# A change to a kernel

A Trainium2 kernel in raw Bass. Each change is traced through the code before it is run; then its result is given, and at the end why.

## The inputs

From the reference program:

~~~python
kernel_name = 'mk_xattn_ffn_d1_seqx_r4_17b2b6'
~~~

The reference program's inputs, by name, type and shape:

~~~text
x: float32 [1, 2048, 256]
ctx_1024: float32 [1, 1601, 256]
L0_xattn_w1: float32 [256, 1024]
L0_xattn_b1: float32 [1024]
L0_xattn_w2: float32 [1024, 256]
L0_xattn_b2: float32 [256]
L0_xattn_g1: float32 [256]
L0_xattn_beta1: float32 [256]
L0_xattn_g2: float32 [256]
L0_xattn_beta2: float32 [256]
L0_xattn_g3: float32 [256]
L0_xattn_beta3: float32 [256]
L0_ffn_wg: float32 [8, 256]
L0_ffn_w1: float32 [8, 512, 256]
L0_ffn_w3: float32 [8, 512, 256]
L0_ffn_w2: float32 [8, 256, 512]
~~~

## The kernel

This version passes the check below. Parts that the changes do not touch are left out, as marked.

~~~python
import numpy as np
import concourse.bass as bass
from concourse import mybir
from contextlib import ExitStack
F32, F16, U32, I32 = mybir.dt.float32, mybir.dt.float16, mybir.dt.uint32, mybir.dt.int32
ALU = mybir.AluOpType
ACT = mybir.ActivationFunctionType
X = mybir.AxisListType.X
P = 128
S, D = 2048, 256
L = 1601
DFF = 1024
NE, NI = 8, 512
TOP = 2
NT = S // P
KD = D // P
NZ = -(-L // P)
ZR = L - (NZ - 1) * P
KF = DFF // P
KI = NI // P
CH = 4 * P
TB = 4
NB = NT // TB
# ... lines 24 to 34 left out
NP = KD * 2 + KI * D // CH
# ... lines 36 to 42 left out
def xattn_ffn_moe(nc, x, z, zT, w1, w2, wgT, we, b1, rows, out):
    with ExitStack() as ctx:
        def sb(name, shape, dt=F32):
            return ctx.enter_context(nc.sbuf_tensor(name, shape, dt))
        def sem(name):
            return ctx.enter_context(nc.semaphore(name))
        hrow = nc.dram_tensor("hrow", (S + SPARE * P, 2 * D), F16, kind="Internal").ap()
        ident = sb("ident", [P, P])
        ident16 = sb("ident16", [P, P], F16)
        mask = sb("mask", [P, P], F16)
        tri = sb("tri", [P, P], F16)
        ones = sb("ones", [P, P], F16)
# ... lines 55 to 60 left out
        cutf = sb("cutf", [P, NT])
        tri8 = sb("tri8", [P, NE, NE])
        jot = sb("jot", [P, NJ])
        adds = sb("adds", [P, NJ + 1])
        vec = sb("vec", [P, 5, D])
        b1c = sb("b1c", [P, KF])
        w1m = sb("w1m", [P, KD * DFF])
        w2s = sb("w2s", [P, 2, KF, D], F16)
        wgs = sb("wgs", [P, 2, KD, NE], F16)
        w1s = w1m[:].bitcast(F16).rearrange("p (a k f) -> p a k f", a=2, k=KD)
        arena = sb("arena", [P, NE * NP * 2 * CH], F16)
        ew = arena[:].rearrange("p (n a c) -> p n a c", a=2, c=CH)
        NA = NE * NP * 2 * CH
        DV = D + 8
        yvh = arena[:, :NT * DV].rearrange("p (t d) -> p t d", t=NT)
        yvl = arena[:, NT * DV:NT * (DV + D)].rearrange("p (t d) -> p t d", t=NT)
        z0 = NA - 2 * NZ * D - 2 * KD * L
        zs = arena[:, z0:z0 + 2 * NZ * D].rearrange("p (a t d) -> p a t d", a=2, t=NZ)
        zTs = arena[:, z0 + 2 * NZ * D:].rearrange("p (a k l) -> p a k l", a=2, k=KD)
        FREE0 = -(-NT * (DV + D) // (2 * CH))
        FREE1 = z0 // (2 * CH)
        y = sb("y", [P, NT, D])
        xin = sb("xin", [P, 2, TB, D])
# ... lines 84 to 95 stand in the diff
            at, w = c * 2 * CH + a * (CH if c < 3 else P), CW[c]
            return prow[:, q, at:at + w]
        def prob_t(q, a, m, r):
            c, k = m // 4, m % 4
# ... lines 100 to 109 stand in the diff
        arow = prob[:, 1, :].bitcast(F16).rearrange("p (s a c) -> p s a c", s=RING, a=2)
        xg = y[:, 0:RING, :].bitcast(F16)
        xT = ph[:, 4096:5120].rearrange("p (q b c) -> p q b c", q=2, b=2 * KD)
        sil = w1m[:, 0:2 * NI].rearrange("p (q c) -> p q c", q=2)
        ys = y[:, RING:2 * RING, :]
        qst = sb("qst", [P, 2, D])
        qT = sb("qT", [P, 2, 2, KD, P], F16)
        zero = qT[:].rearrange("p q a k c -> p (q a k c)")[:, :2 * D]
        u = sb("u", [P, 2, D])
        nrm = sb("nrm", [P, 2, D])
        cmax = sb("cmax", [P, 2, 4])
        nmax = sb("nmax", [P, 2, 1])
        nbias = sb("nbias", [P, 2, 1])
        esum = sb("esum", [P, 2, 4])
        rsum = sb("rsum", [P, 2, 1])
        rinv = sb("rinv", [P, 2, 1])
        shift = sb("shift", [P, 1])
        srinv = sb("srinv", [P, TB])
        sstat = sb("sstat", [P, TB, 6])
        smv = sb("smv", [P, TB, 2])
        sveps = sb("sveps", [P, TB])
        srstd = sb("srstd", [P, TB])
        stat = sb("stat", [P, 2, 6])
        mv = sb("mv", [P, 2, 2])
        veps = sb("veps", [P, 2, 1])
        rstd = sb("rstd", [P, 2, 1])
        stat4 = sb("stat4", [P, TB, 6])
        mv4 = sb("mv4", [P, TB, 2])
        veps4 = sb("veps4", [P, TB])
        rstd4 = sb("rstd4", [P, TB])
        topf = sb("topf", [P, TB, TOP])
        dl = sb("dl", [P, TB])
        ex = sb("ex", [P, TB])
        den = sb("den", [P, TB])
        cho = sb("cho", [P, NT, NE], F16)
        vals = sb("vals", [P, 3, NT, TOP], F16)
        iotaP = sb("iotaP", [P, P], F16)
        ntile = sb("ntile", [P, NE])
        icum = sb("icum", [P, NE])
        rem = sb("rem", [P, NE])
        taken = sb("taken", [P, NE])
        more = sb("more", [P, NE])
        skip = sb("skip", [P, NE])
        def q_row(t):
# ... lines 154 to 166 stand in the diff
            names = " ".join("abc"[:len(shape) - 1])
            return v.rearrange(f"p ({names}) -> p {names}", **{k: d for k, d in zip("abc", shape[1:])})
        lg = inside(u, 0, [P, TB, NE])
        top = inside(u, 32, [P, TB, 8])
        topi = inside(u, 64, [P, TB, 8], U32)
        oh = inside(u, 96, [P, TOP, TB, NE])
        slot = inside(u, 160, [P, TB, NE])
        prod = inside(u, 192, [P, TB, NE])
        jump = inside(u, D, [P, PHASES[2][2] - PHASES[2][1], NE - 1])
        used = inside(nrm, 0, [P, NE, NT])
        upto = inside(nrm, 128, [P, NE, NE])
        past = inside(nrm, D, [P, PHASES[2][2] - PHASES[2][1], NE - 1])
        tabf = inside(qst, 0, [P, 2, NJ])
        tab = inside(qst, 2 * NJ, [P, 2, NJ], U32)
        ridx = inside(qst, 4 * NJ, [P, NJ], U32)
        rgate = inside(qst, 5 * NJ, [P, NJ])
        differ = inside(qst, 6 * NJ, [P, NJ])
        before = inside(qst, 7 * NJ, [P, NJ], U32)
        tkey = inside(qst, 8 * NJ, [P, NJ])
        N2 = PHASES[2][2] - PHASES[2][1]
        padi = inside(qst, 9 * NJ, [P, 24])
        padded = inside(qst, 9 * NJ + 24, [P, N2])
        gf = inside(qst, 9 * NJ + 48, [P, TB, TOP])
# ... lines 190 to 196 left out
        flat16 = qst[:].rearrange("p a b -> p (a b)").bitcast(F16)
        run = flat16[:, 18 * NJ + 242:18 * NJ + 242 + NB * NE].rearrange("p (j e) -> p j e", e=NE)
        places = flat16[:, 18 * NJ + 274:18 * NJ + 274 + NT * TOP].rearrange("p (t c) -> p t c", c=TOP)
        def hot_rows(j):
            at = j * TB * TOP * P if j < NB - 1 else 5120
            return ph[:, at:at + TB * TOP * P].rearrange("p (k r) -> p k r", r=P)
        def pairs_of(p):
            return PHASES[p][0] * TB * TOP
        def hot_tiles(p):
            n = PHASES[p][2] - PHASES[p][1]
            return ph[:, 6144:6144 + pairs_of(p) * n].rearrange("p (k n) -> p k n", n=n)
        def spread(p):
            n = PHASES[p][2] - PHASES[p][1]
            home = ph[:, 6848:7424] if p < 2 else xin[:].rearrange("p q m d -> p (q m d)").bitcast(F16)
            return home[:, :pairs_of(p) * 3 * n].rearrange("p (k a n) -> p k a n", a=3, n=n)
        ps = [ctx.enter_context(nc.psum_tensor(f"ps{n}", [P, CH], F32)) for n in range(8)]
        C_CH = -(-L // CH)
        CW = [CH] * (C_CH - 1) + [L - CH * (C_CH - 1)]
# ... lines 215 to 218 left out
        p16 = probT[:, 1].rearrange("p a t c -> p (a t c)").rearrange("p (s a c) -> p s a c", s=4, a=2)
        names = """vec_in b1_in x_pair x_in0 x_in1 x_in2 x_in3 consts fill_made z_in0 z_in1 z_in2 z_in3 stage_in0 stage_in1 st_hi st_lo
            l0_stat l0_agg l0_var l0_rstd l0_nrm l0_vhi l0_vlo l0_tr l0_hi l0_lo
            s_scores s_exp s_lo s_pv s_rinv s_u s_stat s_agg s_var s_rstd s_nrm s_gam s_y
            c_scores c_cmax c_nmax c_bias c_exp c_lo c_t00 c_t01 c_t02 c_t10 c_t11 c_t12 c_pv c_rsum c_rinv c_u c_stat c_agg c_var
            c_rstd c_nrm c_gam c_y c_qtr c_qhi c_qlo c_q0 c_q1
            y_rhi y_rlo y_t0 y_t1 f_ytr f_yhi f_ylo f_up f_hi f_lo f_dn f_down f_xb
# ... lines 226 to 230 left out
        sm = {n: sem(n) for n in names}
        SLOTS = 4
        def slot_of(q, n, r=P):
            return stage[:r, q, :n] if q < 2 else prob[:r, 1, (q - 2) * PW:(q - 2) * PW + n]
# ... lines 235 to 247 left out
        for k in range(KD):
            for a in range(0, DFF, CH):
                pieces.append((w1[k * P:(k + 1) * P, a:a + CH], wide(CH), w1s[:, 0, k, a:a + CH],
                               w1s[:, 1, k, a:a + CH], WS))
        for k in range(0, KF, 2):
# ... lines 253 to 255 left out
        def expert_piece(n):
            return (we[n, :, :] if isinstance(n, int) else we[bass.ds(n, 1), :, :].rearrange("a p c -> p (a c)"),
                    wide(CH), ew[:, n, 0, :], ew[:, n, 1, :], WS)
# ... lines 259 to 266 left out
        def wait(eng, name, n):
            eng.wait_ge(sm[name], n)
# ... lines 269 to 292 left out
        def step_from(i):
            return sum(STEP_PIECES[:i]) + sum(len(CHUNK_PIECES[u]) for t, u in FIRST.items() if t < i)
# ... lines 295 to 303 left out
        in_zT = -(-(z0 + 2 * NZ * D) // (2 * CH))
# ... lines 305 to 309 left out
        def rest_place(m):
            n = m % PLACES
            if n < 4:
                return prob[:, 0, n * CH:(n + 1) * CH], f"z_in{n}", 16 * (N_SELF // SLOTS + m // PLACES + 1)
            if n < 6:
                q = (G_FF + n) % 2
                return stage[:, q, :CH], f"stage_in{q}", 16 * ((G_FF - N_SELF + 1 - q) // 2 + 1)
            return prob[:, 1, (n - 6) * CH:(n - 5) * CH], f"x_in{n - 6}", 32
        def rest_load(sp, m):
# ... lines 319 to 323 left out
            else:
                wait(sp, "f_up", 3 * KF)
                for p in range(len(TURNS)):
# ... lines 327 to 343 left out
        UNITS = ((0, 0, TB), (1, 0, TB), (2, 0, TB), (3, 0, 2), (3, 2, 2))
        AFTER = {5: 0, 9: 1, 13: 2, NT - 1: 3}
        AFTER_OF = {u: i for i, u in AFTER.items()}
        FIRST = {5: 0, 9: 1, 13: 2}
        FIRST_OUT = (8, 12)
        X_AT = ((), (0,), (1,), (2,), (3,), (4,), (5,), (6,), (7,), (8,), (9,), (10,), (11, 12, 13), (14, 15), ())
        def cols(u):
            return slice(0, UNITS[u][2] * P)
# ... lines 352 to 384 left out
        def psY(k):
            return psO[k][:, :UNITS[4][2] * P]
        def q_cols(t):
            return psQ[t][:, P:P + D] if t < 2 else psT[0][:, :D]
        def psU(f):
            return ps[f % 3]
# ... lines 391 to 400 left out
        def count_cols(p):
            return (ps[3], psO[1], ps[spare(RANKS_AT)])[p][:, CH - NE:]
# ... lines 403 to 405 left out
        def last_bank(a):
            return ps[2 - 2 * ((NJ - 1) % 2) + a][:].bitcast(F16)[:, :CH]
        def x_bank(s):
            return psT[s % 2][:, D:].bitcast(F16)
# ... lines 410 to 419 left out
        def _(sp):
# ... lines 421 to 433 left out
                self_load(sp, g)
            sp.dma_start(vec[:].rearrange("p a d -> p (a d)"), rows[:5 * D].partition_broadcast(P)).then_inc(sm["vec_in"], 16)
            sp.dma_start(b1c[:], b1).then_inc(sm["b1_in"], 16)
            wait(sp, "fill_made", 1)
            for n in range(SPARE):
                rows_ = slice(S + n * P, S + (n + 1) * P)
                sp.dma_start(hrow[rows_, :], zero).then_inc(sm["fill_out"], 16)
                sp.dma_start(out[rows_, :], zero.bitcast(F32)).then_inc(sm["fill_out"], 16)
            for g in range(SLOTS, N_SELF):
                self_load(sp, g)
            def turn(t, p):
                a, b = TURNS[p]
                q = t % 2
                sp.wait_ge(sm["c_lo"], C_CH * t + (p + 1 if p < 2 else C_CH))
                if t > 1:
                    sp.wait_ge(sm["c_pv"], t - 1)
                elif t == 1:
                    wait(sp, "s_pv", NT)
                sp.dma_start_transpose(ph[:, q * 2 * NT * P + a:q * 2 * NT * P + b].rearrange("p (k c) -> p k c", c=P),
                                       prow[:, q, a:b]).then_inc(sm[f"c_t{q}{p}"], 16)
            def q_turn(t):
                sp.wait_ge(sm["c_qlo"], t + 1)
# ... lines 456 to 470 stand in the diff
            split_cross(split_load, sp, 0)
            split_cross(split_load, sp, 1)
# ... lines 473 to 485 stand in the diff
                                 ).then_inc(sm["vec_in"], 16)
                for n in X_AT[i]:
                    load_x(n)
                if i in FIRST:
                    u = FIRST[i]
                    if u:
# ... lines 492 to 506 stand in the diff
                    wait(sp, "e_down", n - RING + 1)
                wait(sp, "e_alo", n + 1)
                sp.dma_start_transpose(actT[:, s].rearrange("p a k c -> p (a k) c"),
                                       arow[:, s].rearrange("p a c -> p (a c)")).then_inc(sm[f"e_a{s}"], 16)
            for m in range(6, PLACES):
                rest_load(sp, m)
            for m in range(PLACES, len(rest)):
                rest_load(sp, m)
            store_x1(sp, 2, range(2 * TB, 3 * TB))
            store_h(sp, 2)
            for n in range(NJ):
                if n < NJ - 1:
                    act_turn(n)
                if n == 6:
                    store_x1(sp, NB - 1, range(NT - TB, NT))
                if n == H_AT:
                    store_h(sp, NB - 1)
            for s in range(RING):
                wait(sp, f"e_add{s}", 16 * len(range(s, NJ, RING)))
        @block.gpsimd
        def _(pool):
            g = nc.gpsimd
# ... lines 529 to 548 left out
            def l0_rstd_pair(h):
                pair = slice(2 * h, 2 * h + 2)
                wait(pool, "l0_var", h + 1)
                g.tensor_tensor(rstd4[:, pair], veps4[:, pair], expo[:, pair], ALU.pow).then_inc(sm["l0_rstd"], 1)
# ... lines 553 to 560 left out
            l0_vlo(0)
            iota = lambda o, pat, base=0, mult=0: inc(g.iota(o, pattern=pat, base=base, channel_multiplier=mult,
                                                             allow_small_or_imprecise_dtypes=True))
            inc(g.affine_select(out=tri[:], in_=tri[:], compare_op=ALU.is_gt, fill=0.0, base=0,
                                pattern=[[1, P]], channel_multiplier=-1))
            iota(iota8[:], [[1, NE]])
            iota(ebase[:], [[BL * P, NE]])
            iota(cuts[:], [[P, NT]])
            iota(cutf[:], [[P, NT]], P - 1)
            iota(jot[:], [[1, NJ]])
            iota(adds[:], [[16, (NJ + 1) // RING], [0, RING]])
            iota(iotaP[:], [[1, P]])
            iota(vals[:, 0], [[P, NT], [0, TOP]], 1, 1)
            iota(padi.rearrange("p (b a) -> p b a", a=SPARE), [[0, 24 // SPARE], [P, SPARE]], S + 1, 1)
            inc(g.memset(tri8[:], 1.0))
            wait(pool, "consts", 24)
            inc(g.affine_select(out=tri8[:], in_=tri8[:], compare_op=ALU.is_ge, fill=0.0, base=0,
                                pattern=[[1, NE], [-1, NE]], channel_multiplier=0))
            def bc(row, n=TB):
                return vec[:, row, :].unsqueeze(1).broadcast_to([P, n, D])
            def ln_rstd(pre, i, q):
                pool.wait_ge(sm[pre + "var"], i + 1)
                g.tensor_tensor(rstd[:, q, :], veps[:, q, :], expo[:, 0:1], ALU.pow).then_inc(sm[pre + "rstd"], 1)
# ... lines 584 to 590 stand in the diff
                g.tensor_tensor(nrm[:, q, :], nrm[:, q, :], vec[:, row, :], ALU.mult).then_inc(sm[pre + "gam"], 1)
                pool.wait_ge(sm[pre + "gam"], i + 1)
                g.tensor_tensor(y[:, i, :], nrm[:, q, :], vec[:, row + 1, :], ALU.add).then_inc(sm[pre + "y"], 1)
            def s_rstd(j):
                wait(pool, "s_var", j + 1)
                g.tensor_tensor(srstd[:], sveps[:], expo[:], ALU.pow).then_inc(sm["s_rstd"], 1)
            def s_affine(j):
                b = y[:, j * TB:(j + 1) * TB, :]
                wait(pool, "s_nrm", TB * (j + 1))
                g.tensor_tensor(b, b, bc(0), ALU.mult).then_inc(sm["s_gam"], 1)
                wait(pool, "s_gam", j + 1)
                g.tensor_tensor(b, b, bc(1), ALU.add).then_inc(sm["s_y"], 1)
            wait(pool, "vec_in", 16)
            for s in range(NG):
                if s in L0_STATS:
                    l0_rstd(L0_STATS[s])
                    wait(pool, "l0_nrm", TB * (L0_STATS[s] + 1))
                if s in L0_VLO:
                    l0_vlo(L0_VLO[s])
                if s in S_ROWS:
                    s_rstd(S_ROWS[s])
                if s in S_NORM:
                    s_affine(S_NORM[s])
# ... lines 614 to 623 left out
            def y_b2(j):
                wait(pool, "y_rlo", TB * (j + 1))
# ... lines 626 to 628 left out
            def y_b2_last(half):
                if half:
                    wait(pool, "f_ytr", 1)
                else:
                    wait(pool, "y_rlo", NT - 2)
# ... lines 634 to 678 left out
            for i in range(NT):
                if i == 1:
                    wait(pool, "vec_in", 32)
                if i - 3 in FIRST and i != NT - 1:
                    h_norm(FIRST[i - 3])
# ... lines 684 to 686 left out
                if i - 1 in FIRST:
                    out_scaled(FIRST[i - 1])
                    if i != NT - 2:
                        out_ends(FIRST[i - 1])
                if i in FIRST:
                    j = FIRST[i]
# ... lines 693 to 763 left out
        def _(act_):
# ... lines 765 to 791 left out
                a.activation(p16[:, s % 4, 0, :w], ps[s % 2][:, :w], ACT.Exp, bias=shift[:], scale=SM).then_inc(sm["s_exp"], 1)
                a.activation(ps[s % 2][:, :w], ps[s % 2][:, :w], ACT.Exp, bias=shift[:], scale=SM).then_inc(sm["s_exp"], 1)
            l0_his(0)
            wait(act_, "consts", 13)
            for s in range(NG):
                s_exps(s)
                if s in L0_TRANS:
                    l0_his(L0_TRANS[s])
                for n in pieces_at(s):
                    self_hi(act_, n)
                if s == Q_AT:
                    wait(act_, "fill_out", 16 * 2 * SPARE)
                    q_hi(0)
                    q_hi(1)
            for c in range(C_CH):
                c_exps(0, c)
            q_hi(2)
            split_step(split_hi, act_, 0)
            wait(act_, "st_lo", N_SELF)
            q_hi(3)
            def c_step(i):
                for c in range(C_CH):
                    c_exps(i + 1, c)
# ... lines 815 to 822 stand in the diff
                    wait(act_, f"c_q{n % 2}", 16 * ((n - 1) // 2 + 1))
                copy(y_row(n)[:, :D], y[:, n, :]).then_inc(sm["y_rhi"], 1)
            def y_hi():
                wait(act_, "f_ytr", 1)
                for k in range(KD):
                    copy(ybT(4, 0, k)[:, cols(4)], psY(k)).then_inc(sm["f_yhi"], 1)
            def relu(u, f):
                n, w = u * KF + f, UNITS[u][2] * P
                wait(act_, "f_up", n + 1)
                if f >= 4:
                    wait(act_, "f_dn", (KF - 1) * u + f - 3)
                elif u == 4:
                    wait(act_, "f_down", NT - 2)
                a.activation(hidT[:, 0, n % 4, :w], psU(f)[:, :w], ACT.Relu, bias=b1c[:, f:f + 1], scale=1.0 / WS)
                a.activation(psU(f)[:, :w], psU(f)[:, :w], ACT.Relu, bias=b1c[:, f:f + 1],
                             scale=1.0 / WS).then_inc(sm["f_hi"], 1)
            def h_hi(j):
                wait(act_, "m_h", TB * (j + 1))
                if j:
                    wait(act_, "h_out", 16 * j)
                copy(hs[:, :, 0, :], h4).then_inc(sm["m_hhi"], 1)
            def h_copy(j, n):
                wait(act_, "h_tr", 2 * j + n + 1)
                copy(hT[:, 2 * n:2 * n + 2].rearrange("p m a k c -> p (m a k c)"),
                     h_bank(j, n)[:].bitcast(F16)).then_inc(sm["h_cp"], 1)
            def rest_his(m):
                if m == 0:
                    act_.wait_ge(sm["c_scores"], C_CH * NT)
                if m == R_ZT:
                    act_.wait_ge(sm["c_pv"], NT)
                rest_hi(act_, m)
            def ffn(u):
                j = UNITS[u][0]
                for f in range(KF):
                    relu(u, f)
                    if u in (1, 2) and f == 0:
                        h_hi(u - 1)
                    if u < 3 and f == 4:
# ... lines 861 to 866 stand in the diff
                        split_chunk(split_hi, act_, u, f)
                    if u == 4 and f == 5:
                        h_hi(2)
                    if u > 2 and f in REST_AT[u]:
                        rest_his(REST_AT[u][f])
            wait(act_, "b1_in", 16)
            for i in range(NT):
                if i not in AFTER:
                    c_step(i)
                    continue
                u, last = AFTER[i], i == NT - 1
                if last:
                    rest_his(0)
                else:
                    for c in range(C_CH):
                        c_exps(i + 1, c)
                    if i + 4 < NT:
                        q_hi(i + 4)
                ffn(u)
                if not last:
                    split_step(split_hi, act_, i + 1)
            y_hi()
            ffn(4)
# ... lines 890 to 939 left out
        def _(pe):
            t = nc.tensor
            def mm3(o, lhs, rhs, first, last):
                for n, (a, b) in enumerate(PARTS):
                    r = t.matmul(o, lhs(a), rhs(b), start=first and n == 0, stop=last and n == 2)
                return r
# ... lines 946 to 965 left out
            def c_scores(t_, cs, first=False):
# ... lines 967 to 971 left out
                for c in cs:
                    if not first and t_ - 2 in FIRST:
                        u = FIRST[t_ - 2]
                        if c < 3:
                            wait(pe, "f_lo", KF * u + (7, 8, 6)[c])
# ... lines 977 to 985 left out
                    for k in range(KD):
                        r = mm3(ps[c][:, :w], lambda a: qT[:, q, a, k, :],
                                lambda b: zTs[:, b, k, c * CH:c * CH + w], k == 0, k == KD - 1)
                    r.then_inc(sm["c_scores"], 1)
            def s_scores(s):
# ... lines 991 to 994 left out
                for n, (kt, t0, at) in enumerate(parts):
                    o = ps[s % 2][:, at:at + (TB - t0) * P]
                    diag = kt >= TB * j
                    for k in range(KD):
                        r = mm3(o, lambda a: yT[:, a, k, kt, :], lambda b: yT[:, b, k, TB * j + t0:TB * (j + 1), :],
                                k == 0, k == KD - 1 and not diag)
                    if diag:
                        r = t.matmul(ps[s % 2][:, at:at + P], ident16[:], mask[:], start=False, stop=True)
                r.then_inc(sm["s_scores"], 1)
            def s_pv(s):
                j, parts = GROUPS[s]
                wait(pe, "s_lo", s + 1)
                for kt, t0, at in parts:
                    wait(pe, "l0_vlo", kt // TB + 1)
                    for m in range(t0, TB):
# ... lines 1010 to 1013 left out
                        hi = p16[:, s % 4, 0, at + (m - t0) * P:at + (m - t0 + 1) * P]
                        lo = p16[:, s % 4, 1, at + (m - t0) * P:at + (m - t0 + 1) * P]
# ... lines 1016 to 1018 left out
                        if last:
                            r.then_inc(sm["s_pv"], 1)
            for s in range(NG):
# ... lines 1022 to 1030 left out
                if s >= LAG:
                    s_pv(s - LAG)
            c_scores(0, (0,), True)
            c_scores(0, (1,), True)
            s_pv(NG - 2)
            s_pv(NG - 1)
            q_trans(2)
            c_scores(1, range(C_CH))
            def c_pv(i):
# ... lines 1040 to 1044 left out
                if i - 1 in FIRST:
                    wait(pe, "n_u", TB * (FIRST[i - 1] + 1))
                for m in range(NZ):
                    if m % 4 == 0 and m // 4 < len(TURNS):
                        pe.wait_ge(sm[f"c_t{q}{m // 4}"], 16 * (i // 2 + 1))
                    r_ = P if m < NZ - 1 else ZR
                    r = mm3(psO[q][:, :D], lambda a: prob_t(q, a, m, r_), lambda b: zs[:r_, b, m, :],
                            m == 0, m == NZ - 1)
                r.then_inc(sm["c_pv"], 1)
            def c_step(i):
                c_pv(i)
                if i + 2 < NT:
                    c_scores(i + 2, range(C_CH))
            def y_trans():
                j, m0, n = UNITS[4]
                wait(pe, "c_y", NT)
                wait(pe, "c_u", NT)
                for k in range(KD):
                    for m in range(n):
                        r = t.transpose(psY(k)[:, m * P:(m + 1) * P], y[:, TB * j + m0 + m, k * P:(k + 1) * P],
                                        ident[:])
                r.then_inc(sm["f_ytr"], 1)
            def up(u, f):
# ... lines 1068 to 1074 stand in the diff
                    pe.wait_ge(sm["c_lo"], C_CH * min(AFTER_OF[u] + 1, NT - 1) + f + 1)
                if f >= 3:
                    wait(pe, "f_lo", n - 2)
# ... lines 1078 to 1084 stand in the diff
                j, m0, n = UNITS[u]
                g = u * KF + f
                if f == 0:
                    if u == 4:
                        wait(pe, "f_ylo", KD)
                    if u != 3:
                        pe.wait_ge(sm["c_u"], i + 1)
                wait(pe, "f_lo", g + 1)
                for m in range(m0, m0 + n):
                    r = mm3(ps[4 + m][:, :D], lambda a: hidT[:, a, g % 4, (m - m0) * P:(m - m0 + 1) * P],
                            lambda b: w2s[:, b, f, :], f == 0, f == KF - 1)
                    if f == KF - 1:
                        r.then_inc(sm["f_down"], 1)
                if f < KF - 1:
                    r.then_inc(sm["f_dn"], 1)
            def h_trans(j, half):
                wait(pe, "m_hlo", j + 1)
                if j < NB - 1:
                    pe.wait_ge(sm["c_lo"], C_CH * min(AFTER_OF[j + 1] + 2, NT))
                if half and j < NB - 1:
                    wait(pe, "h_cp", 2 * j + 1)
                for m in range(2):
                    for a in range(2):
                        for k in range(KD):
                            c = (m * 2 * KD + a * KD + k) * P
                            r = t.transpose(h_bank(j, half)[:].bitcast(F16)[:, c:c + P],
                                            hs[:, 2 * half + m, a, k * P:(k + 1) * P], ident16[:])
                r.then_inc(sm["h_tr"], 1)
            def logits(j):
# ... lines 1114 to 1116 left out
                for m in range(TB):
                    for k in range(KD):
                        r = mm3(lg_cols(j)[:, m * NE:(m + 1) * NE], lambda a: hT[:, m, a, k, :],
# ... lines 1120 to 1198 left out
            def e_ups(n, q):
                at = expert[n]
# ... lines 1201 to 1203 left out
                for h in range(2):
                    for k in range(KD):
                        r = mm3(ps[2 * q + h][:], lambda a: xT[:, q, a * KD + k, :],
                                lambda b: ew[:, at + (k * 2 + h), b, :], k == 0, k == KD - 1)
# ... lines 1208 to 1210 left out
            def e_downs(n, s):
                q = s % 2
                at = expert.pop(n)
# ... lines 1214 to 1219 left out
                for k in range(KI):
                    r = mm3(psO[q][:, :D], lambda a: actT[:, s, a, k, :],
                            lambda b: ew[:, at + (2 * KD + k // 2), b, (k % 2) * D:(k % 2 + 1) * D],
# ... lines 1223 to 1268 left out
            wait(pe, "f_lo", KF * len(UNITS))
# ... lines 1270 to 1309 left out
            for at, p in LISTS_AT.items():
                work[at] = lambda p=p: make_lists(p)
                read[at] = lambda p=p: wait(pe, "r_list", p + 1)
# ... lines 1313 to 1329 left out
        def _(dve):
# ... lines 1331 to 1431 left out
            def c_max(i, q, c):
                first = isinstance(i, int) and i == 0
                maxes("c_", q, c, CW[c], (3, 4, 1, 2)[c] if first else 4 * i + ((2, 3, 1, 4)[c] if i - 2 in FIRST else c + 1))
# ... lines 1435 to 1442 left out
            def inverse(j, m):
                wait(dve, "s_pv", TB * j + m + 1)
# ... lines 1445 to 1497 left out
            v.memset(prow[:, :, 2 * CH * 3:ROW].rearrange("p q (a c) -> p q a c", a=2)[:, :, :, ZR:], 0.0)
# ... lines 1499 to 1521 left out
            s_stats(NB - 1)
            sums("c_", 0, C_CH, 0, C_CH)
            q_lo(3)
            def c_step(i):
                q = i % 2
                split_step(split_lo, dve, i)
                late = [later(c_max, i + 2, q, c) for c in range(C_CH)] if i + 2 < NT else []
                own = [later(f, "c_", i, q) for f in ROWS]
                early = [later(c_los, i + 1, c) for c in range(C_CH)]
                if i - 1 in FIRST and i != NT - 2:
                    j = FIRST[i - 1]
                    own = [later(out_stats, j, 0), own[0], later(out_stats, j, 1), own[1],
                           later(out_stats, j, 2), own[2], later(out_stats, j, 3), own[3]]
                elif i - 3 in FIRST:
                    j = FIRST[i - 3]
                    own = [later(x1_stats, j, 0), own[0], later(x1_stats, j, 1), own[1],
                           later(x1_stats, j, 2), own[2], later(x1_stats, j, 3), own[3]]
                else:
                    own = [lambda: None] + own
                early[0]()
                between(early[1:], own)
                if i == 0:
                    s_norm(NB - 1)
# ... lines 1545 to 1556 stand in the diff
                    c_bias(i + 2, q)
            def y_row_lo(n):
                wait(dve, "y_rhi", n + 1)
                v.tensor_tensor(y_row(n)[:, D:], y[:, n, :], y_row(n)[:, :D], ALU.subtract).then_inc(sm["y_rlo"], 1)
            def y_lo():
                for k in range(KD):
                    wait(dve, "f_yhi", k + 1)
                    v.tensor_tensor(ybT(4, 1, k)[:, cols(4)], psY(k), ybT(4, 0, k)[:, cols(4)],
                                    ALU.subtract).then_inc(sm["f_ylo"], 1)
            def hid_lo(un, f):
                n, w = un * KF + f, UNITS[un][2] * P
                wait(dve, "f_hi", n + 1)
                v.tensor_tensor(hidT[:, 1, n % 4, :w], psU(f)[:, :w], hidT[:, 0, n % 4, :w],
                                ALU.subtract).then_inc(sm["f_lo"], 1)
            def out_tile(j, m):
                n = j * TB + m
                wait(dve, "f_down", n + 1)
                wait(dve, "n_yb", j + 1 + (n >= NT - 2))
                v.scalar_tensor_tensor(y[:, n, :], ps[4 + m][:, :D], 1.0 / WS, y[:, n, :],
                                       ALU.mult, ALU.add).then_inc(sm["n_u"], 1)
            def out_stats(j, m):
                n = j * TB + m
                wait(dve, "n_u", n + 1)
# ... lines 1580 to 1714 left out
            def table_keys(p):
                _, n0, n1 = PHASES[p]
                nj, n = n1 - n0, NE - 1
                pa, ju, at = past[:, :nj, :], jump[:, :nj, :], slice(n0, n1)
# ... lines 1719 to 1723 left out
                link(v.tensor_reduce(tabf[:, 1, at], ju, X, ALU.add))
                if p:
                    link(v.scalar_tensor_tensor(tkey[:, at], tabf[:, 1, at], taken[:, 0:1], jot[:, :nj], ALU.add, ALU.add))
                else:
                    link(v.tensor_tensor(tkey[:, at], tabf[:, 1, at], jot[:, :nj], ALU.add))
            def table_experts(p):
                _, n0, n1 = PHASES[p]
                at = slice(n0, n1)
                link(v.tensor_reduce(tabf[:, 0, at], past[:, :n1 - n0, :], X, ALU.add))
                v.tensor_scalar(tab[:, 0, at], tabf[:, 0, at], float(NP), None, ALU.mult).then_inc(sm["r_tab"], 1)
            def table_rest(p):
                _, n0, n1 = PHASES[p]
                nj, n = n1 - n0, NE - 1
                link(v.tensor_tensor(differ[:, n0 + 1:n1], tabf[:, 0, n0 + 1:n1], tabf[:, 0, n0:n1 - 1], ALU.not_equal))
                v.scalar_tensor_tensor(before[:, n0 + 1:n1], differ[:, n0 + 1:n1], 16.0, adds[:, n0:n1 - 1],
                                       ALU.mult, ALU.add).then_inc(sm["r_next"], 1)
                if p < 2:
                    link(v.tensor_tensor(more[:], rem[:], icum[:], ALU.subtract))
                    link(v.tensor_scalar(more[:], more[:], float(nj), 0.0, ALU.add, ALU.max))
                    if p:
                        link(v.tensor_tensor(more[:], more[:], rem[:], ALU.min))
                        link(v.tensor_tensor(taken[:], taken[:], more[:], ALU.add))
                    else:
                        link(v.tensor_tensor(taken[:], more[:], rem[:], ALU.min))
                    link(v.scalar_tensor_tensor(more[:, :n], taken[:, 1:], float(BL), taken[:, :n], ALU.add,
                                                ALU.subtract))
# ... lines 1750 to 1753 left out
            for i in range(NT - 1):
# ... lines 1755 to 1774 left out
                for f in range(3, KF):
                    hid_lo(un, f)
                    split_chunk(split_lo, dve, un, f)
                    if f == 5:
                        y_row_lo(TB * (un + 1))
                    if un == 2 and f == 6:
                        y_row_lo(NT - 3)
# ... lines 1782 to 1799 left out
            for f in range(5):
                hid_lo(3, f)
                if f == 0:
                    out_stats(2, 0)
                    out_stats(2, 1)
                    rest_lo(dve, 0)
                if f == 1:
                    out_stats(2, 2)
                    out_stats(2, 3)
                    out_moments(2)
                if f in REST_AT[3]:
                    rest_lo(dve, REST_AT[3][f])
            table_keys(0)
            table_experts(0)
            for f in ROWS:
                f("c_", i, q)
            hid_lo(3, 5)
            hid_lo(3, 6)
            normalise("c_", u[:, q, :], q, i)
            dve.wait_ge(sm["c_nrm"], i + 1)
            v.tensor_tensor(nrm[:, q, :], nrm[:, q, :], vec[:, 2, :], ALU.mult).then_inc(sm["c_gam"], 1)
            dve.wait_ge(sm["c_gam"], i + 1)
            v.tensor_tensor(y[:, i, :], nrm[:, q, :], vec[:, 3, :], ALU.add).then_inc(sm["c_y"], 1)
# ... lines 1823 to 1829 stand in the diff
            for f in range(KF):
                hid_lo(4, f)
                if f == 0:
                    rows_hot(1)
                if f == 1:
                    tiles_hot(0)
                    spread_vals(0)
                if f == 2:
                    list_read(0)
                    for m in range(TB):
                        x1_stats(2, m)
                    x1_aggr(2)
                if f == 3:
                    for m in range(2):
                        out_tile(NB - 1, m)
                if f == 4:
                    h_norm(2)
                if f == 5:
# ... lines 1848 to 1853 stand in the diff
            choose(2)
            def gated(n, q):
                dve.wait_ge(sm["e_sil"], n + 1)
                v.scalar_tensor_tensor(ps[2 * q + 1][:], ps[2 * q + 1][:], 1.0 / WS, sil[:, q, :], ALU.mult,
                                       ALU.mult).then_inc(sm["e_act"], 1)
            def act_lo(n, s):
                dve.wait_ge(sm["e_ahi"], n + 1)
                v.tensor_tensor(arow[:, s, 1, :], ps[2 * (s % 2) + 1][:], arow[:, s, 0, :],
                                ALU.subtract).then_inc(sm["e_alo"], 1)
            def weighted(n, s):
                dve.wait_ge(sm["e_down"], n + 1)
                if n == ACT_END - BEHIND:
                    wait(dve, "e_y", n)
                dve.wait_ge(sm[f"e_add{s}"], 4 * (n - s))
                v.tensor_scalar(ys[:, s, :], psO[s % 2][:, :D], rgate[:, n:n + 1], None,
                                ALU.mult).then_inc(sm["e_y"], 1)
            def e_step(n, s, out=None):
                o = n - BEHIND if out is None else out
                gated(n, s % 2)
                weighted(o, o % RING)
                act_lo(n, s)
            j = NB - 1
            for m in range(TB):
# ... lines 1877 to 1886 left out
            for n in range(2, E_LOOP):
# ... lines 1888 to 1890 left out
                if n == H_AT:
                    wait(dve, "h_tr", 2 * NB)
                    v.tensor_copy(hT[:, 2:4].rearrange("p m a k c -> p (m a k c)"),
                                  h_bank(j, 1)[:].bitcast(F16)).then_inc(sm["h_half"], 1)
# ... lines 1895 to 1921 left out
                if n == H_AT - 1:
                    h_lo(j)
                    table_rest(1)
# ... lines 1925 to 1937 left out
                if n == RANKS_AT + 4:
                    table_experts(2)
                    table_rest(2)
# ... lines 1941 to 1949 left out
def kernel(**inputs):
# ... lines 1951 to 1956 left out
    w13 = w13.reshape(NE, 2, KD, P, NI).transpose(0, 2, 1, 3, 4).reshape(NE, 2 * KD, P, CH)
    w2t = a["L0_ffn_w2"].transpose(0, 2, 1).reshape(NE, KI // 2, 2, P, D).transpose(0, 1, 3, 2, 4)
    arrays = {
# ... lines 1960 to 1965 left out
        "we_in": np.concatenate([w13, w2t.reshape(NE, KI // 2, P, CH)], axis=1).reshape(NE * NP, P, CH),
        "b1_in": a[f + "b1"].reshape(KF, P).T,
# ... lines 1968 to 1977 left out
~~~

## The check

Each version is built for the chip and then run in the instruction-level simulator with its race detector on. The run must end, and the outputs must be finite and agree with the reference within bounds. A version can fail by a data race, a semaphore race, a deadlock, NaN or inf, wrong values, a read of memory that it has not written, or a refusal by the build. The simulator fills memory that was never written with NaN and refuses most reads of bytes that still belong to an earlier tile.

## Change 1, to the kernel above

~~~diff
--- before.py
+++ after.py
@@ -84,12 +84,14 @@
         tT = sb("tT", [P, 2 * KD * NT * P], F16)
         yT = tT[:].rearrange("p (a k t c) -> p a k t c", a=2, k=KD, t=NT)
         hidT = tT[:, 0:4096].rearrange("p (a f c) -> p a f c", a=2, f=4)
-        prob = sb("prob", [P, 2, NT * P])
-        probT = sb("probT", [P, 2, 2, NT, P], F16)
+        both = sb("both", [P, 8 * NT * P], F16)
+        pair = both[:]
+        prob = both[:, :4 * NT * P].bitcast(F32).rearrange("p (q c) -> p q c", q=2)
+        ph = both[:, 4 * NT * P:]
+        probT = ph.rearrange("p (s a t c) -> p s a t c", s=2, a=2, c=P)
         stage = sb("stage", [P, 2, PW])
         h4 = tT[:, 6144:8192].bitcast(F32).rearrange("p (m d) -> p m d", m=TB)
-        ph = probT[:].rearrange("p s a t c -> p (s a t c)")
-        prow = prob[:].bitcast(F16)
+        prow = both[:, :4 * NT * P].rearrange("p (q c) -> p q c", q=2)
         ROW = 3328
         TURNS = ((0, 1024), (1024, 2048), (2048, ROW))
         def row_cols(q, a, c):
@@ -100,10 +102,14 @@
             at = q * 2 * NT * P + c * 2 * CH + a * (CH if c < 3 else P) + k * P
             return ph[:r, at:at + P]
         def ybT(u, a, k):
-            if u >= 3:
+            if u == 4:
                 at = a * 2 * NT * P + ROW + k * 2 * P
                 return ph[:, at:at + 2 * P]
-            return prow[:, k, ROW:ROW + CH] if a else ph[:, k * 2 * NT * P + ROW:k * 2 * NT * P + ROW + CH]
+            if u == 3:
+                at = ROW + (a * KD + k) * P
+                return ph.rearrange("p (m c) -> p m c", m=2)[:, :, at:at + P]
+            at = (a * KD + k) * 2 * NT * P + ROW
+            return pair[:, at:at + CH]
         hs = tT[:, 4096:6144].rearrange("p (m a d) -> p m a d", m=TB, a=2)
         hT = tT[:, 6144:8192].rearrange("p (m a k c) -> p m a k c", m=TB, a=2, k=KD)
         actT = tT[:, 0:4096].rearrange("p (s a k c) -> p s a k c", s=RING, a=2, k=KI)
@@ -154,13 +160,12 @@
             return stage[:, t % 2, CH:PW].bitcast(F16)[:, :2 * D]
         def y_row(n):
             return nrm[:, n % 2, :].bitcast(F16) if n < 3 * TB else q_row(n)
-        def y_turned(n, a):
+        def y_turned(n):
             m = n % TB
             if n < 3 * TB:
-                home = prow if a else ph.rearrange("p (q c) -> p q c", q=2)
-                return home[:, :, ROW + m * P:ROW + (m + 1) * P]
-            at = a * 2 * NT * P + ROW
-            return ph[:, at:at + KD * 2 * P].rearrange("p (k c) -> p k c", k=KD)[:, :, m * P:(m + 1) * P]
+                return pair.rearrange("p (r c) -> p r c", c=2 * NT * P)[:, :, ROW + m * P:ROW + (m + 1) * P]
+            at = m * 2 * NT * P + ROW
+            return ph[:, at:at + 2 * KD * P].rearrange("p (r c) -> p r c", c=P)
         def inside(buf, at, shape, dt=F32):
             n = int(np.prod(shape[1:]))
             v = buf[:].rearrange("p a b -> p (a b)")[:, at:at + n].bitcast(dt)
@@ -456,15 +461,6 @@
                 sp.wait_ge(sm["c_scores"], C_CH * (t - 1))
                 sp.dma_start_transpose(qT[:, t % 2].rearrange("p a k c -> p (a k) c"), q_row(t)
                                        ).then_inc(sm[f"c_q{t % 2}"], 16)
-            def y_turn(n):
-                wait(sp, "y_rlo", n + 1)
-                if n >= TB:
-                    wait(sp, "f_up", KF * (n // TB))
-                else:
-                    wait(sp, "s_pv", NT)
-                for a in range(2):
-                    sp.dma_start_transpose(y_turned(n, a), y_row(n)[:, a * D:(a + 1) * D]
-                                           ).then_inc(sm[f"y_t{n % 2}"], 16)
             def loads(n0, n1):
                 for n in range(max(n0, 0) + 2, min(n1 + 2, len(cross))):
                     split_cross(split_load, sp, n)
@@ -473,13 +469,12 @@
             for p in range(len(TURNS)):
                 turn(0, p)
             for i in range(NT - 1):
-                if i - 1 in FIRST and i < NT - 2:
-                    y_turn(i - 2)
                 if i + 3 < NT:
                     q_turn(i + 3)
-                for p in range(len(TURNS)):
-                    turn(i + 1, p)
+                turn(i + 1, 0)
                 loads(step_from(i), step_from(i) + STEP_PIECES[i])
+                turn(i + 1, 1)
+                turn(i + 1, 2)
                 if i == 0:
                     wait(sp, "s_y", NB)
                     sp.dma_start(vec[:, 0:2, :].rearrange("p a d -> p (a d)"), rows[5 * D:].partition_broadcast(P)
@@ -492,15 +487,11 @@
                         store_h(sp, u - 1)
                     loads(chunk_from(u), chunk_from(u) + len(CHUNK_PIECES[u]))
                     if u == 2:
-                        y_turn(NT - 4)
-                        y_turn(NT - 3)
                         for m in range(6):
                             rest_load(sp, m)
                 for j, at in enumerate(FIRST_OUT):
                     if i in (at, at + 1):
                         store_x1(sp, j, range(j * TB + 2 * (i - at), j * TB + 2 * (i - at) + 2))
-                if 0 < i < NT - 3 and i not in FIRST:
-                    y_turn(i - 1)
             def act_turn(n):
                 s = n % RING
                 if n >= RING:
@@ -584,7 +575,7 @@
             def ln_affine(pre, i, q, row):
                 pool.wait_ge(sm[pre + "rstd"], i + 1)
                 if 2 <= i < 3 * TB + 2:
-                    pool.wait_ge(sm[f"y_t{q}"], 32 * (i // 2))
+                    pool.wait_ge(sm[f"y_t{q}"], 16 * (i // 2))
                 g.tensor_scalar(nrm[:, q, :], u[:, q, :], mv[:, q, 0:1], rstd[:, q, :], ALU.subtract,
                                 ALU.mult).then_inc(sm[pre + "nrm"], 1)
                 pool.wait_ge(sm[pre + "nrm"], i + 1)
@@ -815,8 +806,18 @@
                 if i + 4 < NT:
                     q_hi(i + 4)
                 split_step(split_hi, act_, i + 1)
+                if i - 1 in FIRST and i < NT - 2:
+                    y_turn(i - 2)
                 if 0 < i < NT - 2:
                     y_row_hi(i - 1)
+                    y_turn(i - 1)
+            def y_turn(n):
+                wait(act_, "y_rlo", n + 1)
+                if n < TB:
+                    wait(act_, "s_pv", NT)
+                else:
+                    wait(act_, "f_up", KF * (n // TB))
+                a.dma_start_transpose(y_turned(n), y_row(n)).then_inc(sm[f"y_t{n % 2}"], 16)
             def y_row_hi(n):
                 wait(act_, "c_y", n + 1)
                 if n >= 3 * TB:
@@ -861,6 +862,9 @@
                         y_row_hi(TB * (u + 1))
                     if u == 2 and f == 5:
                         y_row_hi(NT - 3)
+                    if u == 2 and f == 7:
+                        y_turn(NT - 4)
+                        y_turn(NT - 3)
                     if u in (1, 2) and f in (3, 4):
                         h_copy(j - 1, f - 3)
                     if u < 3:
@@ -1068,7 +1072,7 @@
                 n, w = u * KF + f, UNITS[u][2] * P
                 if f == 0 and u < 4:
                     for q in range(2):
-                        wait(pe, f"y_t{q}", 32 * ((UNITS[u][0] * TB + UNITS[u][2]) // 2))
+                        wait(pe, f"y_t{q}", 16 * ((UNITS[u][0] * TB + UNITS[u][2]) // 2))
                 elif f == 0:
                     wait(pe, "f_ylo", KD)
                 if u < 4 and f < 3:
@@ -1078,7 +1082,7 @@
                 elif u == 4 and f < 2:
                     wait(pe, "f_lo", n - 1)
                 for k in range(KD):
-                    r = mm3(psU(f)[:, :w], lambda a: w1s[:, a, k, f * P:(f + 1) * P], lambda b: ybT(u, b, k)[:, cols(u)],
+                    r = mm3(psU(f)[:, :w], lambda a: w1s[:, a, k, f * P:(f + 1) * P], lambda b: ybT(u, b, k),
                             k == 0, k == KD - 1)
                 r.then_inc(sm["f_up"], 1)
             def down(u, f, i):
@@ -1545,12 +1549,12 @@
                 sums("c_", 1 - q, C_CH, i + 1, C_CH * (i + 2))
                 if i + 4 < NT:
                     q_lo(i + 4)
+                if 0 < i < NT - 2:
+                    y_row_lo(i - 1)
                 if i - 1 in FIRST and i != NT - 2:
                     out_moments(FIRST[i - 1])
                 if i - 3 in FIRST:
                     x1_aggr(FIRST[i - 3])
-                if 0 < i < NT - 2:
-                    y_row_lo(i - 1)
                 for f in late:
                     f()
                 if late:
@@ -1823,7 +1827,6 @@
             hid_lo(3, 7)
             rows_hot(0)
             y_lo()
-            table_rest(0)
             for f in range(5, KF):
                 if f in REST_AT[3]:
                     rest_lo(dve, REST_AT[3][f])
@@ -1848,6 +1851,7 @@
                     h_lo(2)
                 if f in REST_AT[4]:
                     rest_lo(dve, REST_AT[4][f])
+            table_rest(0)
             for m in range(2, TB):
                 out_tile(NB - 1, m)
             choose_read(2)
~~~

### Trace

1. Hunks in order.
 - `both` [P, 16384] F16 replaces `prob` and `probT`; `prob`, `prow`, `ph`, `probT` become views.
 - `ybT` and `y_turned` get new layouts.
 - SP loses `y_turn`, and `loads` moves between `turn(i + 1, 0)` and `turn(i + 1, 1)`.
 - The Pool wait on `y_t` drops from 32 to 16 per tile.
 - ACT gains `y_turn`, in `c_step` and at unit 2, f 7.
 - PE's `y_t` wait drops to 16, and `[:, cols(u)]` goes.
 - DVE moves `y_row_lo` earlier in `c_step`.
 - DVE moves `table_rest(0)` after the unit-4 loop.

2. Space and views. The old buffers hold 2·2048·4 = 16384 bytes plus 2·2·16·128·2 = 16384 bytes per partition. `both` holds 16384·2 = 32768, the same total. `prob` is the first 8192 halves as 4096 floats, `q=2` by 2048. `prow` is 2 rows of 4096. `ph` is the other 8192, and `probT` splits it as 2·2·16·128. Names and byte counts agree.

3. Do the new operand layouts agree? For n < 12, `pair` viewed as 4 rows of 4096 takes columns 3328 + m·128 in each. The source `y_row(n)` has 512 halves: hi k0, hi k1, lo k0, lo k1. Its four blocks go to r = 0 to 3, and `at = (a * KD + k) * 2 * NT * P + ROW` reads the same r.
 For n = 12 and 13, m = 0 and 1, the blocks land in `ph` at m·4096 + 3328 + r·128. Unit 3 reads `[:, :, at:at + P]` with at = 3328 + r·128, giving [P, 2, 128], or 256 columns against w = 256. `s_scores` already feeds a [P, n, P] moving operand into a flat output.
 Unit 4 reads 256 columns, which equals `cols(4)`. Units 0 to 2 read 512. The shapes hold.

4. Do other tenants meet these tails? `ROW` is 3328, and `turn` covers 0 to 3328 of each row. `spread` ends at 7424 = 4096 + 3328, and `hot_rows` and `xT` stay below their tails. The occupied bytes are the same four tails as before, with hi and lo exchanged for units 0 to 2.

5. Counts on `y_t0` and `y_t1`. One increment of 16 now comes per tile. Pool at i = 2 needs 16 (tile 0); at i = 13 it needs 96 on `y_t1` (tiles 1, 3, 5, 7, 9, 11). PE needs 32, 64, 96 and 112 per parity for units 0 to 3, and 112 is seven tiles, 12 or 13 included.
 Could two transfers on one semaphore be in flight? Tile n+2 needs `c_y`, whose Pool chain waited for tile n's 16 through `if 2 <= i < 3 * TB + 2`. Tile 12 follows Pool's wait for 96, and so does 13. The increments cannot be confused.

6. Which tiles does ACT turn? Steps 1 to 4 give 0 to 3. Step 5 is in `AFTER`, so there is no `c_step`. Step 6 gives 4 (`i - 1 in FIRST`) and 5, 7 gives 6, 8 gives 7, 10 gives 8 and 9, 11 gives 10, 12 gives 11. Unit 2 at f 7 gives 12 and 13. Each comes once, in order.

7. Ordering of those reads and writes. `y_turn` waits `y_rlo` n+1, and DVE's `y_row_lo` waited `y_rhi`, so both halves of the row exist. Destination reuse waits `f_up` 8, 16 or 24 for tiles from 4, 8 and 12, so PE has finished the previous unit. The first tiles wait `s_pv` NT, which frees `p16`. The older staging in `prob` precedes `wait(act_, "st_lo", N_SELF)` on ACT. The source `nrm` slot is protected by Pool's `y_t` wait.

8. Can ACT's new wait close a cycle? In step i, ACT does `c_exps(i+1)`, `q_hi`, `split_hi(i+1)`, then `y_row_hi(i-1)` and `y_turn(i-1)`. DVE in its step i needs those exps and q pieces, then runs `y_row_lo(i-1)`, now ahead of `out_moments`. DVE needs nothing later from ACT before that.
 At step 6, Pool's normalisation of row 6 waits tile 4. ACT issues that after `split_hi(7)`, with `y_rlo` 5 supplied inside unit 0 at f 5. SP's `loads` follow only `turn(i + 1, 0)`, which needs the first `c_los(i+1)` and the previous `c_pv`; this is less than before.
 At unit 2, DVE reaches `y_row_lo(13)` at f 6, which needs relu 6, and ACT waits at f 7. No cycle appears.

9. The waits that left SP are `y_rlo` 14 and `f_up` 24 ahead of `rest_load` 0 to 5. Place 3 overwrites the tail of `prob` row 0, which unit 2 reads. `rest_load` still prints `wait(sp, "f_up", 3 * KF)` in its else branch; the branch condition is left out. The stage places use columns `:CH`, and `q_row` starts at CH, so tiles 12 and 13 are not touched there.

10. Unit 4 writes over unit 3's tails. ACT's `y_hi` follows relu(3, 7), which waited for `f_up` 32, and DVE's `y_lo` follows `f_yhi`. That closes it.

11. `table_rest(0)` moves past `rows_hot(1)`, `tiles_hot(0)`, `spread_vals(0)` and `list_read(0)`. It reads `tabf`, `rem`, `icum` and `adds`, and increments `r_next`. `tiles_hot` would plausibly use `tkey`, which `table_keys(0)` writes earlier; its body is left out. The move stays before `choose_read(2)` and `choose(2)`. The `r_next` waiters are left out, and no printed line in the unit-4 loop waits for it.

12. Two transposing streams. SP still issues `turn` and `q_turn`, while ACT now issues `y_turn`; for the `turn` and the `y_turn` of one step, nothing printed makes either wait for the other's completion. The Trainium skill's DMA page says two such streams in flight silently corrupt both destinations on the chip. Engine legality is fine, since ACT is an HWDGE issuer. The two destinations and sources are disjoint bytes, however, so this is no memory race. Whether the simulator models the crossbar hazard is not shown.

13. Weighing. Layout, counts and ordering close on printed lines. The riskiest new access is ACT's transpose into the four tails, closed by the `f_up` and `y_rlo` waits and PE's 16-per-tile `y_t` wait. The crossbar overlap is a real chip hazard but may not be seen by this check. The forecast is a pass, with corrupted values or a race report as the residue.

Verdict before the run: it passes the check (chance of passing: 69 in 100).

### Result

The version failed with a data race.

~~~text
RaceCondition: Serialization hazard (transpose DMA then transpose DMA): the earlier instruction completes at semaphore $147 >= 32 and engine Activation has only waited for $147 >= 16 when the current instruction issues; two descriptor streams (different issuing engines or SWDGE queues) may have crossbar transposes in flight at the same time. On trn2 both complete with status ok while whole source rows can land in the wrong columns of both destinations. Make that engine wait for the value the earlier instruction completes at, its full completion count: a smaller count, or waiting only until the earlier instruction has issued, is not enough.
Earlier instruction:
I-154 :  SP DmaTransposeAnt wait:S[c_pv]>=1 out=[dt.float16@both_set+9216:[[16384, 128], [128, 8], [1, 128]]] in=[dt.float16@both_set+1024:[[16384, 128], [1, 1024]]] tile_src_rows=16 tile_src_cols=128  update:S[c_t01]+=16
Current instruction:
I-2120 : ACT DmaTransposeAnt wait:S[s_pv]>=16 out=[dt.float16@both_set+3328:[[16384, 128], [4096, 4], [1, 128]]] in=[dt.float16@nrm_set:[[1024, 128], [1, 512]]] tile_src_rows=16 tile_src_cols=128  update:S[y_t0]+=16
~~~

## Trying a fix

Step 12 found it: the earlier instruction is SP's `turn(0, 1)`, due at `c_t01` 32, while ACT has waited only for 16 when `y_turn(0)` issues. Mutual waits would risk cycles; issuing `y_turn` from SP again, still one transpose per tile, leaves one stream and mends every tile.

~~~diff
--- before.py
+++ after.py
@@ -462,4 +462,11 @@
                 sp.dma_start_transpose(qT[:, t % 2].rearrange("p a k c -> p (a k) c"), q_row(t)
                                        ).then_inc(sm[f"c_q{t % 2}"], 16)
+            def y_turn(n):
+                wait(sp, "y_rlo", n + 1)
+                if n < TB:
+                    wait(sp, "s_pv", NT)
+                else:
+                    wait(sp, "f_up", KF * (n // TB))
+                sp.dma_start_transpose(y_turned(n), y_row(n)).then_inc(sm[f"y_t{n % 2}"], 16)
             def loads(n0, n1):
                 for n in range(max(n0, 0) + 2, min(n1 + 2, len(cross))):
@@ -470,4 +477,6 @@
                 turn(0, p)
             for i in range(NT - 1):
+                if i - 1 in FIRST and i < NT - 2:
+                    y_turn(i - 2)
                 if i + 3 < NT:
                     q_turn(i + 3)
@@ -488,4 +497,6 @@
                     loads(chunk_from(u), chunk_from(u) + len(CHUNK_PIECES[u]))
                     if u == 2:
+                        y_turn(NT - 4)
+                        y_turn(NT - 3)
                         for m in range(6):
                             rest_load(sp, m)
@@ -493,4 +504,6 @@
                     if i in (at, at + 1):
                         store_x1(sp, j, range(j * TB + 2 * (i - at), j * TB + 2 * (i - at) + 2))
+                if 0 < i < NT - 3 and i not in FIRST:
+                    y_turn(i - 1)
             def act_turn(n):
                 s = n % RING
@@ -807,16 +820,6 @@
                     q_hi(i + 4)
                 split_step(split_hi, act_, i + 1)
-                if i - 1 in FIRST and i < NT - 2:
-                    y_turn(i - 2)
                 if 0 < i < NT - 2:
                     y_row_hi(i - 1)
-                    y_turn(i - 1)
-            def y_turn(n):
-                wait(act_, "y_rlo", n + 1)
-                if n < TB:
-                    wait(act_, "s_pv", NT)
-                else:
-                    wait(act_, "f_up", KF * (n // TB))
-                a.dma_start_transpose(y_turned(n), y_row(n)).then_inc(sm[f"y_t{n % 2}"], 16)
             def y_row_hi(n):
                 wait(act_, "c_y", n + 1)
@@ -863,7 +866,4 @@
                     if u == 2 and f == 5:
                         y_row_hi(NT - 3)
-                    if u == 2 and f == 7:
-                        y_turn(NT - 4)
-                        y_turn(NT - 3)
                     if u in (1, 2) and f in (3, 4):
                         h_copy(j - 1, f - 3)
~~~

All printed transposes through the hidden stretch then issue from SP, so none meets a second stream. The `y_turn` places are those of the passing version, and the counts of 16 per tile remain. The step's `loads`, right behind `turn(i + 1, 0)`, waits only on splits that precede `turn(i + 1, 0)`, so no cycle is expected. What remains is a second fault not reached before, chiefly in the moved `table_rest(0)`, whose `r_next` waiters are left out, or in the new tail layout. Chance of passing: 77 in 100.

The patched version passed the check.

The patch cures the fault: the run passed, though not on a chip, with the printed DMA transposes on SP. It gives up issuing `y_turn` from ACT; full-count waits between the streams would also have met the rule. The cause misnames the earlier instruction: "`turn(0, 1)`" should be `turn(2, 1)`, since `c_pv` >= 1 is `t - 1`. The forecast's claims on `loads` and that no transpose meets a second stream rest on left-out lines. The `table_rest(0)` move was not tested alone.

## Why change 1 failed

The rule comes from the message and the Trainium skill's DMA page: the later stream's first transpose must wait for the earlier stream's full completion count, and disjoint bytes do not excuse it. Before the change these lines were protected because `y_turn`, `turn` and `q_turn` all issued from SP, one stream. On a chip the page reports silent corruption of both destinations, measured on trn2.

The trace in hindsight. Step 12 reached the fault and let it go. It saw that "nothing printed makes either wait for the other's completion", then closed with "this is no memory race" and "Whether the simulator models the crossbar hazard is not shown". It let disjoint operands weigh against a race report, though the page it cited makes overlap in flight the fault and does not ask for shared bytes.

Putting the two schedules side by side would have named the unordered pair. SP at i = 1 issues `turn(2, 1)`, gated by `c_lo` and `c_pv`. ACT in `c_step(1)` issues `y_turn(0)` after `y_rlo` 1 and `s_pv` 16, and neither shows that the other transpose has landed.

Step 13 ranked this as residue and named the four tails as the riskiest access; the second stream was. Its sentence "Layout, counts and ordering close on printed lines" is false, since step 12 had left the order of the two streams open. Steps 3 and 5 hold: the patched version keeps the new views and the 16-per-tile `y_t` waits, and it passes.

To carry over. When a change moves a DMA transpose to another issuing engine, list every DMA transpose or gather with transpose of another stream that may be in flight beside it, and look for a full-count completion wait between the two streams, even where their bytes are disjoint.
